# A change to a kernel

A Trainium2 kernel in raw Bass. Each change is traced through the code before it is run; then its result is given, and at the end why.

## The inputs

From the reference program:

~~~python
kernel_name = 'mk_conv_attn_hybrid_d2_conv_nchw128_r4_3943ef'
~~~

The reference program's inputs, by name, type and shape:

~~~text
x: float32 [16, 32, 16, 16]
L0_conv_weight_comp: float32 [32, 169]
L0_conv_kpe: float32 [1, 1, 51, 51]
L1_attn_Wq: float32 [32, 32]
L1_attn_bq: float32 [32]
L1_attn_Wk: float32 [32, 32]
L1_attn_bk: float32 [32]
L1_attn_Wv: float32 [32, 32]
L1_attn_bv: float32 [32]
L1_attn_Wo: float32 [32, 32]
L1_attn_bo: float32 [32]
L1_attn_Ws: float32 [32, 1]
L1_attn_bs: float32 [1]
L1_ffn_ffn_w1: float32 [33, 19, 32, 128]
L1_ffn_ffn_b1: float32 [33, 19, 128]
L1_ffn_ffn_w2: float32 [33, 19, 128, 32]
L1_ffn_ffn_b2: float32 [33, 19, 32]
L1_ffn_wq: float32 [33, 19, 32, 32]
L1_ffn_wk: float32 [33, 19, 32, 32]
L1_ffn_wv: float32 [33, 19, 32, 32]
L1_ffn_wo: float32 [33, 19, 32, 32]
L1_ffn_attn_mask: bool [33, 19]
L1_ffn_ffn_mask: bool [33, 19]
~~~

## The kernel

This version passes the check below. Parts that the changes do not touch are left out, as marked.

~~~python
import numpy as np
import concourse.bass as bass
from concourse import mybir
from contextlib import ExitStack
F32 = mybir.dt.float32
BF16 = mybir.dt.bfloat16
I32 = mybir.dt.int32
U32 = mybir.dt.uint32
U8 = mybir.dt.uint8
U16 = mybir.dt.uint16
ALU = mybir.AluOpType
ACT = mybir.ActivationFunctionType
AX = mybir.AxisListType
P = 128
B, C, HW = 16, 32, 16
S = HW * HW
NH = S // P
NG = B * C // P
GB = B // NG
KS = 51
R = KS // 2
YH = P // HW
NE = 3 * YH
NQ = 9
# ... lines 25 to 27 left out
NCK = C // C8
NB = 2 * HW - 1
NOPS, NSTEPS, HID = 19, 33, 128
SCALE = float(np.float32(1.0 / np.sqrt(C)))
DECAY = float(np.exp(np.float32(-0.1)))
NEG = -1e30
FLOOR = -1e29
NONE = 4 * NSTEPS
CG = C // GB
LIF_ITERS = 10
LIF_BLOCKS = -(-S // LIF_ITERS)
def group_of(o):
    a = abs(o)
    q = 0
    for n, c in enumerate([0, 1, 2, 4, 8]):
        if c <= a:
            q = n
    return 4 + (q if o >= 0 else -q)
def constants():
    ident = np.eye(P, dtype=np.float32)
    blk = np.zeros((P, NG, C), np.float32)
    for q in range(GB):
        blk[q * C:(q + 1) * C, q, :] = 1
    col = np.zeros((P, NG, B), np.float32)
    for g in range(NG):
        for q in range(GB):
            col[q * C:(q + 1) * C, g, g * GB + q] = 1
    rows = np.arange(P)
    same = (rows[:, None] // 32 == rows[None, :] // 32) & (rows[:, None] % B == rows[None, :] % B)
    pick = np.zeros((P, GB, B), np.float32)
    for q in range(GB):
        for b in range(B):
            pick[q * 32 + b, q, b] = 1
    stepcode = np.zeros((P, NSTEPS), np.float32)
    stepcode[:NOPS] = 4.0 * np.arange(NSTEPS - 1, -1, -1) - NONE
    rank = np.tile(NOPS - np.arange(NOPS, dtype=np.float32), (P, 1))
    c = {"constf": np.concatenate([blk.reshape(P, -1), col.reshape(P, -1), same.astype(np.float32),
                                   pick.reshape(P, -1), stepcode, rank], axis=1)}
    i = np.arange(S)[:, None]
    j = np.arange(S)[None, :]
    ok = ((j <= i) & (j >= i - 32)) | (j % 16 == 0) | (j < 4)
# ... lines 69 to 72 left out
def build(nc, d):
    with ExitStack() as ctx:
        def sb(name, shape, dt=F32):
            return ctx.enter_context(nc.sbuf_tensor(name, shape, dt))
        def sem(name):
            return ctx.enter_context(nc.semaphore(name))
        constf = sb("constf", [P, NG * C + NG * B + P + GB * B + NSTEPS + NOPS])
        ident = sb("ident", [P, P])[:, :]
        at = [0]
        def part(t, n):
            a = t[:, at[0]:at[0] + n]
            at[0] += n
            return a
        blk = part(constf, NG * C)
        colsel = part(constf, NG * B)
        pairs = part(constf, P)
        pick = part(constf, GB * B)
        stepcode = part(constf, NSTEPS)[0:NOPS, :]
        rank = part(constf, NOPS)[0:1, :]
        ones256 = sb("ones256", [P, P])
        onesb = sb("onesb", [B, P], BF16)
        maskc = sb("maskc", [P, NH, S])
        eps = sb("eps", [P, 1])
        xin = sb("xin", [P, NH, B, C])
        xrev = sb("xrev", [P, NH, B, C])
        xcc = sb("xcc", [P, C, NH, B])
        sqc = sb("sqc", [P, C, NH, B])
        wx = sb("wx", [P, NCK, NQ, HW])
        filt = sb("filt", [P, NCK, NB, HW])
# ... lines 102 to 104 left out
        convr = sb("convr", [P, CG, S])
        vhalf = sb("vhalf", [P, CG])
        stdv = sb("stdv", [P, CG])
        rstd = sb("rstd", [P, CG])
        tok = sb("tok", [P, NH, B, C])
# ... lines 110 to 117 left out
        table = sb("table", [1, 1])
# ... lines 119 to 126 left out
        NPB, NTB = 3, 2 * GB
# ... lines 128 to 140 left out
        wvl, wor, bvc = wl2[:, 0:GB * C], wl2[:, GB * C:GB * C + C], wl2[:, GB * C + C:GB * C + C + 1]
# ... lines 142 to 147 left out
        wvo = sb("wvo", [P, P])
        bvo = sb("bvo", [P, C])
# ... lines 150 to 171 left out
        NWA = 2 * GB * C + 2 * C
# ... lines 173 to 177 left out
        tabd = nc.dram_tensor("step_table", [NOPS, NSTEPS + 1], I32)
        psum = ctx.enter_context(nc.psum_tensor("bank", [P, 8 * 512], F32))
        bank = [psum[:, i * 512:(i + 1) * 512] for i in range(8)]
        s_xrev, s_xin, s_id, s_cf, s_mask, s_wx, s_kx, s_wl1, s_wl2, s_tabl = (sem(n) for n in (
            "reversed_x_loaded", "x_loaded", "identity_loaded", "constf_loaded", "mask_loaded", "filter_weights_loaded", "kpe_loaded",
            "attn_weights_loaded", "attn_value_weights_loaded", "step_masks_loaded"))
# ... lines 184 to 186 left out
        s_zero = sem("pool_constants_written")
        s_filtD, s_filtP = sem("filter_rows_by_dve"), sem("filter_rows_by_pool")
        s_toep, s_toepA, s_toepD = sem("toeplitz_in_psum"), sem("toeplitz_copied_by_act"), sem("toeplitz_copied_by_dve")
        s_mean, s_xc, s_sq, s_vh, s_vhs, s_vp, s_std, s_rstd = (sem(n) for n in (
            "mean_in_psum", "x_centred", "x_squared", "half_vars_in_psum", "half_vars_copied", "vars_in_psum",
            "deviation_ready", "rstd_ready"))
        s_conv, s_convA, s_convD = sem("conv_in_psum"), sem("conv_scaled_by_act"), sem("conv_scaled_by_dve")
# ... lines 194 to 198 left out
        s_task, s_da, s_dd = sem("task_in_psum"), sem("task_drained_by_act"), sem("task_drained_by_dve")
# ... lines 200 to 205 left out
        block = ctx.enter_context(nc.Block())
        def wait(eng, s, base, k):
            if type(base) is int and base + k <= 0:
                return
            eng.wait_ge(s, base + k)
        RING = 3
        SCORES = (0, 1, 4)
        AHEAD = len(SCORES)
        TBANK = (4, 0, 7)
        TRING = len(TBANK)
        CBANK = (1, 2, 1, 2)
        NT = NE // 4
        WARM = 20
        TOEP = "AD" * (NE // 2)
        CONVT = "DA"
        PRE = "A" + "A" + "AD" + "A" + "AAAA" + "AAAA" + "AAAA" + "D"
        ATTY = "AAAA"
        YTOK = "AA"
        H0 = "AA" + "AD"
        LPRE = "ADAD" + "ADAD"
        FF = "ADAD" + "ADAD" + "ADAD"
        K_CONVT = 0
        K_WVO = K_CONVT + len(CONVT)
        K_PRE = K_WVO + 2
        K_CUR = K_PRE + NH
        K_Q = K_CUR + 1
        K_V = K_Q + 2 * NG
        K_CNT = K_V + NG
        K_ATT = K_CNT + 1
        K_YTOK = K_ATT + len(ATTY)
        K_H0 = K_YTOK + len(YTOK)
        STATIC = CONVT + PRE + ATTY + YTOK + H0
        assert K_H0 + len(H0) == len(STATIC) and K_ATT == len(CONVT + PRE)
        LATT = LPRE + ATTY
        SPARE = 7
        MAIN = B - GB + 1
        LATTF = LPRE + ATTY[:NG - 1] + FF[:GB] + "A" + FF[GB:]
        K_HF = len(LPRE) + NG - 1
        HBANK = ((0, 1, 4, 2), (5, 6, 7, 3))
        ZBANK = (1, 4, 2, 5)
        PBANK = (6, 7)
        def count(who, owners):
            return sum(o == who for o in owners)
        class Tasks:
            def __init__(self, owners, at=0, a=0, d=0):
                self.owners, self.at, self.a, self.d = owners, at, a, d
            def bank(self, k):
                return bank[8 - RING + k % RING]
            def fill_wait(self, pe, k):
                if k >= RING:
                    who = self.owners[k - RING]
                    n = count(who, self.owners[:k - RING + 1])
                    wait(pe, s_da if who == "A" else s_dd, self.a if who == "A" else self.d, n)
                elif k == 0:
                    wait(pe, s_da, self.a, 0)
                    wait(pe, s_dd, self.d, 0)
            def filled(self, eng, k):
                wait(eng, s_task, self.at, k + 1)
            def drained(self, eng, k):
                wait(eng, s_da, self.a, count("A", self.owners[:k]))
                wait(eng, s_dd, self.d, count("D", self.owners[:k]))
        st = Tasks(STATIC)
        def rep(ap, n):
            p, m = ap.shape
            return ap.unsqueeze(1).broadcast_to([p, n, m])
        def flat(ap):
            names = "abcd"[:len(ap.shape) - 1]
            return ap.rearrange(f"p {' '.join(names)} -> p ({' '.join(names)})")
        def filter_rows(ck, eng, tensor_tensor, done):
            eng.wait_ge(s_wx, 16)
            eng.wait_ge(s_kx, 16)
            a = 0
            for i in range(NQ):
                n = sum(group_of(k - HW + 1) == i for k in range(NB))
                tensor_tensor(filt[:, ck, a:a + n, :], kx[:, a:a + n, :],
                              wx[:, ck, i:i + 1, :].broadcast_to([P, n, HW]), ALU.add).then_inc(done, 1)
                a += n
        def toep_block(n):
            ck, i = divmod(n, NT)
            src = bank[TBANK[n % TRING]].rearrange("p (e x c) -> p c e x", e=4, x=HW)
            return toep[:, ck * C8:(ck + 1) * C8, NE - 4 - 4 * i:NE - 4 * i, :], src
        def next_step(eng, step, reg_r, reg_op, reg_code):
            r = eng.snap(reg_r) + 1
            eng.wait_ge(s_op, r)
            eng.reg_alu(reg_r, reg_r, 1, ALU.add)
            eng.reg_load(reg_op, opi[0:1, 0:1])
            op = eng.snap(reg_op, min_val=0, max_val=NOPS - 1)
            eng.reg_load(reg_code, tab[0:1, bass.ds(op * (NSTEPS + 1) + (NSTEPS - 1) - step, 1)])
        @block.sync
        def _(sp):
            sp.dma_start(flat(wx[:, :, :, :]), d["wx"]).then_inc(s_wx, 16)
            sp.dma_start(flat(xrev[:, :, :, :]).rearrange("p (h n) -> p h n", h=NH),
                         d["xrev"].rearrange("(h p) n -> p h n", p=P)).then_inc(s_xrev, 16)
            sp.dma_start(constf[:, :], d["constf"]).then_inc(s_cf, 16)
            sp.dma_start(wl1[:, :], d["wl1"]).then_inc(s_wl1, 16)
            sp.dma_start(wl2[:, :], d["wl2"]).then_inc(s_wl2, 16)
            sp.dma_start(flat(xin[:, :, :, :]).rearrange("p (h n) -> p h n", h=NH),
                         d["xtok"].rearrange("(h p) n -> p h n", p=P)).then_inc(s_xin, 16)
            sp.dma_start(masks8[:, :, :], d["masks"]).then_inc(s_tabl, 16)
            sp.dma_start(flat(maskc[:, :, :]), d["maskc"]).then_inc(s_mask, 16)
            sp.wait_ge(s_tabi, 1)
            sp.dma_start(tabd[:, :], tabi[:, :]).then_inc(s_tabmove, 16)
# ... lines 308 to 343 left out
            sp.wait_ge(s_out, 32)
        def attention_pool(pool, reg_att=None):
            for b in range(B):
                if reg_att is None:
                    pool.wait_ge(s_ri, b + 1)
                else:
                    att = pool.snap(reg_att) + 1
                    pool.wait_ge(s_ri, att)
                    pool.reg_alu(reg_att, reg_att, 1, ALU.add)
                for ih in range(NH):
                    last = nc.gpsimd.tensor_scalar(prob[b % NPB][:, ih, :], prob[b % NPB][:, ih, :], einv[:, b, ih:ih + 1], 1.0,
                                                   ALU.mult, ALU.mult)
                last.then_inc(s_Pn, 1)
        @block.gpsimd
        def _(pool):
            nc.gpsimd.memset(ones256[:, :], 1.0 / S).then_inc(s_zero, 1)
            nc.gpsimd.memset(eps[:, :], 1e-5).then_inc(s_zero, 1)
            nc.gpsimd.memset(onesb[:, :], 1.0).then_inc(s_zero, 1)
            nc.gpsimd.memset(dsum[:, :], 0.0).then_inc(s_zero, 1)
            nc.gpsimd.memset(qz[:, :, :], 0.0).then_inc(s_zero, 1)
            for ck in (2, 3):
                filter_rows(ck, pool, nc.gpsimd.tensor_tensor, s_filtP)
            wait(pool, s_da, 0, count("A", STATIC[:K_PRE]))
            pool.wait_ge(s_cf, 16)
            nc.gpsimd.tensor_tensor(bdv[:, :], wvo[:, :], blk, ALU.mult).then_inc(s_bdv, 1)
            for g in range(NG):
                wait(pool, s_da, 0, count("A", STATIC[:K_V + g + 1]))
                for h in range(NH):
                    vg = v[:, h, g * GB:(g + 1) * GB, :]
                    nc.gpsimd.tensor_tensor(vg, vg, rep(bvo[:, :], GB), ALU.add).then_inc(s_vb, 1)
            attention_pool(pool)
            reg_att = pool.alloc_register("pool_att")
# ... lines 376 to 393 left out
        def product_pe(pe, t, k, lhsT, rhs, cols):
            t.fill_wait(pe, k)
            pe.matmul(t.bank(k)[:, 0:cols], lhsT, rhs, start=True, stop=True).then_inc(s_task, 1)
        def turn_pe(pe, base, b):
            wait(pe, s_Pn, base, b + 1)
            if b >= 2:
                wait(pe, s_PT, base, b - 1)
            for jh in range(NH):
                for ih in range(NH):
                    mm = pe.transpose(bank[2 + b % 2][:, jh * S + ih * P:jh * S + (ih + 1) * P],
                                      prob[b % NPB][:, ih, jh * P:(jh + 1) * P], ident)
            mm.then_inc(s_T, 1)
# ... lines 406 to 419 left out
            def scores(b):
                if b >= AHEAD:
                    wait(pe, s_P, base, b - AHEAD + 1)
                if not masked and b % GB == 0:
                    t.drained(pe, b // GB + 1)
                for ih in range(NH):
                    mm = pe.matmul(bank[SCORES[b % AHEAD]][:, ih * S:(ih + 1) * S], qz[:, b, ih * P:(ih + 1) * P],
                                   keys[:, b // GB, :], start=True, stop=True)
                mm.then_inc(s_S, 1)
# ... lines 429 to 442 left out
        def _(pe):
            def keep_clock(n):
                for h in range(NH + 1):
                    if h:
                        pe.wait_ge(s_lnc, NH * n + h)
                    for i in range(SPARE):
                        pe.matmul(bank[0], ident[:, 0:P // 2].bitcast(BF16), constf[:, 0:2 * P].bitcast(BF16), start=True, stop=True)
            pe.wait_ge(s_zero, 1)
            for i in range(WARM):
                pe.matmul(bank[0][:, 0:2 * P], ones256[:, 0:P // 2].bitcast(BF16), ones256[:, :].bitcast(BF16), start=True, stop=True)
            def toeplitz(ck):
                for i in range(NT):
                    n = ck * NT + i
                    done = NQ * (ck % 2) + 1 + group_of(4 * i + 3 + YH - 1 - 15)
                    pe.wait_ge(s_filtD if ck < 2 else s_filtP, done)
                    if n >= TRING:
                        pe.wait_ge(s_toepA if TOEP[n - TRING] == "A" else s_toepD, count(TOEP[n - TRING], TOEP[:n - TRING + 1]))
                    for u in range(4):
                        a0 = 4 * i + 3 - u
                        mm = pe.transpose(bank[TBANK[n % TRING]][:, u * P:(u + 1) * P], flat(filt[:, ck, a0:a0 + YH, :]), ident)
                    mm.then_inc(s_toep, 1)
            def convolve(j):
                for who, s in (("A", s_toepA), ("D", s_toepD)):
                    pe.wait_ge(s, count(who, TOEP[:(j + 1) * NT]))
                if j >= 2:
                    pe.wait_ge(s_convA if j % 2 == 0 else s_convD, 1)
                for cg in (2 * j, 2 * j + 1):
                    for hi in range(NH):
                        for q in range(GB):
                            c = cg * GB + q
                            if hi == 0:
                                left, rows = flat(xcc[:, c, :, :]), NH * B
                            else:
                                left, rows = xcc[:, c, 1, :], B
                            mm = pe.matmul(bank[CBANK[j]][q * 32:q * 32 + rows, (cg % 2) * S:(cg % 2 + 1) * S], left,
                                           flat(toep[:, c, (1 - hi) * YH:(3 - hi) * YH, :]), start=(hi == 0), stop=(hi == 1),
                                           tile_position=(0, q * 32))
                mm.then_inc(s_conv, 1)
            def to_tokens(j):
                pe.wait_ge(s_convA if j % 2 == 0 else s_convD, j // 2 + 1)
                for h in range(NH):
                    for cg in (2 * j, 2 * j + 1):
                        mm = pe.matmul(st.bank(K_CONVT + h)[:, cg * GB * B:(cg + 1) * GB * B], convr[:, cg, h * P:(h + 1) * P], pick,
                                       start=(h == 0 and cg == 0), stop=(cg == CG - 1))
                    if j == CG // 2 - 1:
                        mm.then_inc(s_task, 1)
            pe.wait_ge(s_id, 16)
            toeplitz(0)
            pe.wait_ge(s_xrev, 16)
            for h in range(NH):
                mm = pe.matmul(bank[3], ones256[:, :], flat(xrev[:, h, :, :]), start=(h == 0), stop=(h == NH - 1))
            mm.then_inc(s_mean, 1)
            toeplitz(1)
            pe.wait_ge(s_xin, 16)
            pe.matmul(st.bank(K_CONVT + 1)[:, :], ident, xin[:, 1, :, :].rearrange("p b c -> p c b"), start=True, stop=False)
            pe.wait_ge(s_xc, NH)
            convolve(0)
            toeplitz(2)
            pe.wait_ge(s_sq, 2)
            for cg in range(CG):
                mm = pe.matmul(bank[3][:, cg:cg + 1], flat(sqc[:, cg * GB:(cg + 1) * GB, :, :]), ones256[:, 0:1],
                               start=True, stop=True)
            mm.then_inc(s_vh, 1)
            convolve(1)
            pe.wait_ge(s_vhs, 1)
            pe.wait_ge(s_cf, 16)
            pe.matmul(bank[3][:, CG:2 * CG], pairs, vhalf[:, :], start=True, stop=True).then_inc(s_vp, 1)
            toeplitz(3)
            to_tokens(0)
            convolve(2)
# ... lines 513 to 515 left out
            to_tokens(3)
            def transposed(k, src, h):
                st.fill_wait(pe, k)
                for g in range(NG):
                    mm = pe.transpose(st.bank(k)[:, g * P:(g + 1) * P], flat(src[:, h, g * GB:(g + 1) * GB, :]), ident)
                mm.then_inc(s_task, 1)
            def values(t, k, src, g, w):
                t.fill_wait(pe, k)
                for h in range(NH):
                    mm = pe.matmul(t.bank(k)[:, h * P:(h + 1) * P], src[:, g, h * P:(h + 1) * P], w, start=True, stop=True)
                mm.then_inc(s_task, 1)
            pe.wait_ge(s_wl2, 16)
            product_pe(pe, st, K_WVO, wvl, rep(wor, NG), P)
            product_pe(pe, st, K_WVO + 1, bvc.broadcast_to([C, P]), wor, C)
            keep_clock(0)
            for h in range(NH):
                pe.wait_ge(s_ln, h + 1)
# ... lines 533 to 536 left out
            for g in range(NG):
                mm = pe.matmul(st.bank(K_CUR)[0:B, 0:S], wsb[:, g, :], xt[:, g, :], start=(g == 0), stop=(g == NG - 1))
            mm.then_inc(s_task, 1)
            for g in range(NG):
                product_pe(pe, st, K_Q + g, bdq[:, :], xt[:, g, :], S)
# ... lines 542 to 580 left out
            def weight_products(into=PBANK):
                pe.reg_alu(reg_next, reg_code, 2, ALU.bitwise_and)
                with pe.If(pe.snap(reg_next) != 0):
                    pe.reg_alu(reg_loads, reg_r, 16, ALU.mult)
                    loads = pe.snap(reg_loads)
                    pe.wait_ge(s_wA, loads)
                    for i in range(2):
                        pe.matmul(bank[into[i]][:, 0:P], wa[:, i * GB * C:(i + 1) * GB * C],
                                  rep(wa[:, (2 * GB + i) * C:(2 * GB + i + 1) * C], NG), start=True, stop=True).then_inc(s_wp, 1)
# ... lines 590 to 608 left out
                    def all_values():
                        for g in range(NG):
                            values(t, NG + g, hT, g, bdv[:, :])
                    attention_pe(pe, att, t, len(LPRE), hT, False, all_values)
                def count_tasks(owners, attended):
                    if attended:
                        pe.reg_alu(reg_wp, reg_wp, 2, ALU.add)
                        pe.reg_alu(reg_att, reg_att, B, ALU.add)
                    pe.reg_alu(reg_task, reg_task, len(owners), ALU.add)
                    pe.reg_alu(reg_da, reg_da, count("A", owners), ALU.add)
                    pe.reg_alu(reg_dd, reg_dd, count("D", owners), ALU.add)
                def hidden(t, k0, gp):
                    for q in range(GB):
                        rows = slice(q * C, (q + 1) * C)
                        pe.matmul(bank[HBANK[gp][q]][:, :], w1r[rows, :], flat(hT[rows, 2 * gp:2 * gp + 2, :]),
                                  start=True, stop=True, tile_position=(q * C, 0)).then_inc(s_task, 1)
# ... lines 625 to 679 left out
        def drain_y(act, t, k0, g, dst):
            t.filled(act, k0 + g)
            nc.scalar.activation(dst[:, g, :], t.bank(k0 + g)[:, 0:S], ACT.Copy).then_inc(s_da, 1)
        def attention_act(act, base, t, k0, dst, masked, meanwhile=None):
# ... lines 684 to 697 left out
        def _(act):
            act.dma_start(flat(kx[:, :, :]), d["kx"]).then_inc(s_kx, 16)
            act.dma_start(ident, d["identf"]).then_inc(s_id, 16)
            def ln_act(n, copy_tok):
                for h in range(NH):
                    act.wait_ge(s_lnc, NH * n + h + 1)
                    nc.scalar.activation(sq[:, h, :, :], xc[:, h, :, :], ACT.Square).then_inc(s_lns, 1)
                    if h == 0:
                        copy_tok(0)
                for h in range(NH):
                    hb = slice(h * B, (h + 1) * B)
                    act.wait_ge(s_lnv, NH * n + h + 1)
                    nc.scalar.activation(dev[:, hb], var[:, hb], ACT.Sqrt, bias=eps[:, :], scale=1.0 / C).then_inc(s_lnd, 1)
                    if h == 0:
                        copy_tok(1)
            def copy_toep(ck):
                for n in range(ck * NT, (ck + 1) * NT, 2):
                    act.wait_ge(s_toep, n + 1)
                    dst, src = toep_block(n)
                    nc.scalar.activation(dst, src, ACT.Copy).then_inc(s_toepA, 1)
            def scale_conv(j):
                act.wait_ge(s_conv, j + 1)
                for cg in (2 * j, 2 * j + 1):
                    cp = nc.scalar.activation(convr[:, cg, :], bank[CBANK[j]][:, (cg % 2) * S:(cg % 2 + 1) * S], ACT.Copy,
                                              scale=rstd[:, cg:cg + 1])
                cp.then_inc(s_convA, 1)
            copy_toep(0)
            copy_toep(1)
            act.wait_ge(s_xc, NH)
            for i in range(2):
                cs = slice(i * C // 2, (i + 1) * C // 2)
                nc.scalar.activation(flat(sqc[:, cs, :, :]), flat(xcc[:, cs, :, :]), ACT.Square).then_inc(s_sq, 1)
            copy_toep(2)
            act.wait_ge(s_vh, 1)
            nc.scalar.activation(vhalf[:, :], bank[3][:, 0:CG], ACT.Copy).then_inc(s_vhs, 1)
            act.wait_ge(s_zero, 3)
            act.wait_ge(s_vp, 1)
            nc.scalar.activation(stdv[:, :], bank[3][:, CG:2 * CG], ACT.Sqrt, bias=eps[:, :]).then_inc(s_std, 1)
            act.wait_ge(s_rstd, 1)
            scale_conv(0)
            copy_toep(3)
            scale_conv(2)
            def copy(t, k, dst, src):
                t.filled(act, k)
                nc.scalar.activation(dst, src, ACT.Copy).then_inc(s_da, 1)
            def copy_conv_residual(h):
                if h == 1:
                    copy(st, K_CONVT + h, tok[:, h, :, :], st.bank(K_CONVT + h)[:, :].rearrange("p (c b) -> p b c", b=B))
            ln_act(0, copy_conv_residual)
            copy(st, K_WVO, wvo[:, :], st.bank(K_WVO)[:, 0:P])
            copy(st, K_WVO + 1, bvo[:, :], st.bank(K_WVO + 1)[:, 0:C])
            def copy_half(k, h, dst):
                copy(st, k, dst[:, :, h * P:(h + 1) * P], st.bank(k)[:, :].rearrange("p (g s) -> p g s", g=NG))
            copy_half(K_PRE, 0, xt)
            act.wait_ge(s_wl1, 16)
            st.filled(act, K_CUR)
            nc.scalar.activation(cur[:, :], st.bank(K_CUR)[0:B, 0:S], ACT.Identity, bias=bsr[0:B, :]).then_inc(s_da, 1)
            act.wait_ge(s_zero, 5)
            act.wait_ge(s_bd, 1)
            for g in range(NG):
                k = K_Q + g
                st.filled(act, k)
                for q in range(GB):
                    rows = slice(q * C, (q + 1) * C)
                    cp = nc.scalar.activation(qz[rows, g * GB + q, :], st.bank(k)[rows, 0:S], ACT.Identity,
                                              bias=bqs[rows, :], scale=SCALE)
                cp.then_inc(s_da, 1)
            for g in range(NG):
                k = K_Q + NG + g
                st.filled(act, k)
                nc.scalar.activation(kt[:, g, :], st.bank(k)[:, 0:S], ACT.Identity, bias=bkr).then_inc(s_da, 1)
            def copy_values(t, k, g):
                t.filled(act, k)
                nc.scalar.activation(v[:, :, g * GB:(g + 1) * GB, :].rearrange("p h b c -> p h (b c)"),
                                     t.bank(k)[:, 0:S].rearrange("p (h n) -> p h n", h=NH), ACT.Copy).then_inc(s_da, 1)
# ... lines 773 to 848 left out
        def _(dve):
            chain = {"base": 0, "n": 0}
            def link(ins):
                chain["n"] += 1
                ins.then_inc(s_dve, 1)
                dve.wait_ge(s_dve, chain["base"] + chain["n"])
            def copy_toep(ck):
                for n in range(ck * NT + 1, (ck + 1) * NT, 2):
                    dve.wait_ge(s_toep, n + 1)
                    dst, src = toep_block(n)
                    nc.vector.tensor_copy(dst, src).then_inc(s_toepD, 1)
            def scale_conv(j):
                dve.wait_ge(s_conv, j + 1)
                for cg in (2 * j, 2 * j + 1):
                    cp = nc.vector.tensor_scalar(convr[:, cg, :], bank[CBANK[j]][:, (cg % 2) * S:(cg % 2 + 1) * S],
                                                 rstd[:, cg:cg + 1], None, ALU.mult)
                cp.then_inc(s_convD, 1)
            for ck in (0, 1):
                filter_rows(ck, dve, nc.vector.tensor_tensor, s_filtD)
            copy_toep(0)
            dve.wait_ge(s_xrev, 16)
            dve.wait_ge(s_mean, 1)
            for h in range(NH):
                nc.vector.tensor_tensor(xcc[:, :, h, :].rearrange("p c b -> p b c"), xrev[:, h, :, :],
                                        bank[3].rearrange("p (b c) -> p b c", b=B), ALU.subtract).then_inc(s_xc, 1)
            copy_toep(1)
            copy_toep(2)
            dve.wait_ge(s_std, 1)
            nc.vector.reciprocal(rstd[:, :], stdv[:, :]).then_inc(s_rstd, 1)
            dve.wait_ge(s_rstd, 1)
            scale_conv(1)
            copy_toep(3)
            dve.wait_ge(s_cf, 16)
            dve.wait_ge(s_wl1, 16)
            blk3 = blk.rearrange("p (g c) -> p g c", g=NG)
            nc.vector.tensor_tensor(bdq[:, :].rearrange("p (g c) -> p g c", g=NG), rep(wqr, NG), blk3, ALU.mult)
            nc.vector.tensor_tensor(bdk[:, :].rearrange("p (g c) -> p g c", g=NG), rep(wkr, NG), blk3, ALU.mult)
            nc.vector.tensor_scalar(bqs[:, :], bqr, SCALE, None, ALU.mult)
            nc.vector.tensor_scalar(flat(wsb[:, :, :]), colsel, wsr, None, ALU.mult).then_inc(s_bd, 1)
            nc.vector.memset(dec[1][:, :], DECAY)
            nc.vector.memset(dec[0][:, :], DECAY)
# ... lines 890 to 900 left out
            def argmax_op(values):
                link(nc.vector.tensor_reduce(top[:, :], values, AX.X, ALU.max))
                link(nc.vector.scalar_tensor_tensor(hit[:, :], values, top[:, :], rank, ALU.is_ge, ALU.mult))
                link(nc.vector.tensor_reduce(top[:, :], hit[:, :], AX.X, ALU.max))
                nc.vector.tensor_scalar(opi[:, :], top[:, :], -1.0, float(NOPS), ALU.mult, ALU.add).then_inc(s_op, 1)
            def pick_op(r):
                dve.wait_ge(s_row, r)
                dve.wait_ge(s_seen, r)
                link(nc.vector.tensor_copy(row[:, :], bank[0][0:1, 0:C]))
                argmax_op(row[:, 0:NOPS])
            def layernorm(n, residual):
                for h in range(NH):
                    hb = slice(h * B, (h + 1) * B)
                    t = residual(h)
                    link(nc.vector.tensor_reduce(mu[:, hb], t, AX.X, ALU.add))
                    link(nc.vector.tensor_scalar(mu[:, hb], mu[:, hb], -1.0 / C, None, ALU.mult))
                    nc.vector.tensor_tensor(xc[:, h, :, :], t, mu[:, hb].unsqueeze(2).broadcast_to([P, B, C]),
                                            ALU.add).then_inc(s_lnc, 1)
                    if (n, h) == (1, 0):
                        dve.wait_ge(s_lnc, NH * n + 1)
                        argmax_op(xc[0:1, 0, 0, 0:NOPS])
                for h in range(NH):
                    dve.wait_ge(s_lns, NH * n + h + 1)
                    nc.vector.tensor_reduce(var[:, h * B:(h + 1) * B], sq[:, h, :, :], AX.X, ALU.add).then_inc(s_lnv, 1)
                for h in range(NH):
                    hb = slice(h * B, (h + 1) * B)
                    dve.wait_ge(s_lnd, NH * n + h + 1)
                    link(nc.vector.reciprocal(inv[:, hb], dev[:, hb]))
                    nc.vector.tensor_tensor(xh[:, h, :, :], xc[:, h, :, :], inv[:, hb].unsqueeze(2).broadcast_to([P, B, C]),
                                            ALU.mult).then_inc(s_ln, 1)
            dve.wait_ge(s_xin, 16)
            def conv_residual(h):
                conv = st.bank(K_CONVT + h)[:, :].rearrange("p (c b) -> p b c", b=B)
                st.filled(dve, K_CONVT + h)
                if h == 1:
                    return conv
                nc.vector.tensor_tensor(tok[:, h, :, :], xin[:, h, :, :], conv, ALU.add).then_inc(s_dd, 1)
                wait(dve, s_dd, 0, count("D", STATIC[:K_CONVT + 1]))
                return tok[:, h, :, :]
            layernorm(0, conv_residual)
            def copy_half(k, h, dst):
                st.filled(dve, k)
                nc.vector.tensor_copy(dst[:, :, h * P:(h + 1) * P],
                                      st.bank(k)[:, :].rearrange("p (g s) -> p g s", g=NG)).then_inc(s_dd, 1)
            def block_diagonal(dst, src, scale):
                return nc.vector.scalar_tensor_tensor(dst[:, :], src, scale, blk, ALU.mult, ALU.mult)
            copy_half(K_PRE + 1, 1, xt)
            wait(dve, s_da, 0, count("A", STATIC[:K_CUR + 1]))
            dve.wait_ge(s_zero, 4)
            def sweeps():
                for i in range(LIF_ITERS):
                    link(nc.vector.tensor_tensor_scan(mem[:, :], dec[i % 2][:, 0:S], cur[:, :], 0.0, ALU.mult, ALU.add))
                    link(nc.vector.tensor_scalar(dec[1 - i % 2][:, 1:S + 1], mem[:, :], 1.0, DECAY, ALU.is_lt, ALU.mult))
                link(nc.vector.tensor_tensor(diff[:, :], dec[0][:, 0:S], dec[1][:, 0:S], ALU.not_equal))
                link(nc.vector.tensor_reduce(dsum[0:B, 0:1], diff[:, :], AX.X, ALU.max))
                link(nc.vector.transpose(dsumT[:, :], dsum[:, :]))
                link(nc.vector.tensor_reduce(dmax[:, :], dsumT[0:1, :], AX.X, ALU.max))
                link(nc.vector.tensor_copy(unsettled[:, :], dmax[:, :]))
# ... lines 959 to 978 left out
            def row_max(base, b, masked):
                wait(dve, s_S, base, b + 1)
                if masked:
                    for ih in range(NH):
                        m = nc.vector.tensor_tensor_reduce(minus[b % AHEAD][:, ih, :], bank[SCORES[b % AHEAD]][:, ih * S:(ih + 1) * S],
                                                           negm[:, ih, :], -1.0, -FLOOR, ALU.add, ALU.min, nmax[:, b, ih:ih + 1])
                else:
                    m = nc.vector.tensor_reduce(nmax[:, b, :], bank[SCORES[b % AHEAD]][:, :].rearrange("p (h j) -> p h j", h=NH),
                                                AX.X, ALU.max, negate=True)
                m.then_inc(s_nm, 1)
            def invert(base, b, masked):
                wait(dve, s_P, base, b + 1)
                if masked:
                    link(nc.vector.tensor_scalar(esum[:, b, :], esum[:, b, :], 1e-30, None, ALU.max))
                nc.vector.reciprocal(einv[:, b, :], esum[:, b, :]).then_inc(s_ri, 1)
            def copy_probT(base, b):
                wait(dve, s_T, base, b + 1)
                nc.vector.tensor_copy(flat(probT[b % NTB]), bank[2 + b % 2][:, :]).then_inc(s_PT, 1)
# ... lines 997 to 1015 left out
            def attention_rest(base, b, masked):
                if b + 1 < B:
                    invert(base, b + 1, masked)
                copy_probT(base, b)
# ... lines 1020 to 1022 left out
            def attention_residual(h):
                st.filled(dve, K_YTOK + h)
                return st.bank(K_YTOK + h)[:, :].rearrange("p (b c) -> p b c", b=B)
# ... lines 1026 to 1045 left out
            def place_weights(q, r):
                rows = slice(q * C, (q + 1) * C)
                if q == 0:
                    ffa, ffd = dve.snap(reg_ffa), dve.snap(reg_ffd)
                    dve.wait_ge(s_da, ffa)
                    dve.wait_ge(s_dd, ffd)
                    dve.wait_ge(s_wA, r * 16)
                    dve.wait_ge(s_wF, r * 16)
                nc.vector.tensor_copy(w1r[rows, :], wa[:, NWA:NWA + HID])
                if q == GB - 1:
                    nc.vector.tensor_copy(wfs[:, :], wf[:, :]).then_inc(s_w1z, 1)
            def place_next():
                dve.reg_alu(reg_next, reg_code, 3, ALU.bitwise_and)
                with dve.If(dve.snap(reg_next) == 1):
                    r = dve.snap(reg_r)
                    for q in range(GB):
                        place_weights(q, r)
            copy_half(K_H0 + NH + 1, 1, hT)
            def weight_diagonals(of=PBANK):
                dve.reg_alu(reg_next, reg_code, 2, ALU.bitwise_and)
                with dve.If(dve.snap(reg_next) != 0):
                    wp = dve.snap(reg_wp)
                    for i, (diagonal, scale) in enumerate(((bda, SCALE), (bdv, 1.0))):
                        dve.wait_ge(s_wp, wp + (i + 1))
                        block_diagonal(diagonal, bank[of[i]][:, 0:P], scale).then_inc(s_bd2, 1)
                    dve.reg_alu(reg_wp, reg_wp, 2, ALU.add)
# ... lines 1072 to 1088 left out
                    def copy_values(g):
                        t.filled(dve, NG + g)
                        nc.vector.tensor_copy(v[:, :, g * GB:(g + 1) * GB, :].rearrange("p h b c -> p h (b c)"),
                                              t.bank(NG + g)[:, 0:S].rearrange("p (h n) -> p h n", h=NH)).then_inc(s_dd, 1)
                    attention_dve(att, False, copy_values, lambda q: place_weights(q, r))
                def count_tasks(owners, attended):
                    dve.reg_alu(reg_c, reg_c, chain["n"], ALU.add)
                    if attended:
                        dve.reg_alu(reg_att, reg_att, B, ALU.add)
                    dve.reg_alu(reg_task, reg_task, len(owners), ALU.add)
                    dve.reg_alu(reg_da, reg_da, count("A", owners), ALU.add)
                    dve.reg_alu(reg_dd, reg_dd, count("D", owners), ALU.add)
# ... lines 1101 to 1148 left out
def kernel(**inputs):
# ... lines 1150 to 1156 left out
    def swapped(a):
        return _np.swapaxes(a, -1, -2)
    def tok(a):
        return a.reshape(B, C, S).transpose(2, 0, 1).reshape(S, B * C)
    def down(a):
        return _np.tile(a.reshape(1, -1), (P, 1))
    def reps(a):
        return _np.tile(a.reshape(C, -1), (GB, 1))
# ... lines 1165 to 1171 left out
    arrays = {
# ... lines 1173 to 1177 left out
        "wl2": _np.concatenate([_np.tile(at["Wv"].T, (1, GB)), at["Wo"], at["bv"].reshape(C, 1)], axis=1),
        "wa": _np.concatenate([_np.tile(swapped(ff["wq"]), (1, 1, GB)), _np.tile(swapped(ff["wv"]), (1, 1, GB)),
                               swapped(ff["wk"]), ff["wo"], ff["ffn_w1"]], axis=2),
        "wf": _np.concatenate([ff["ffn_w2"], ff["ffn_b1"][:, :, None], _np.tile(ff["ffn_b2"], (1, GB))[:, :, None]], axis=2),
# ... lines 1182 to 1186 left out
    for name, a in arrays.items():
        a = arrays[name] = _np.ascontiguousarray(a)
        d[name] = nc.dram_tensor(name + "_dram", a.shape, _mybir.dt.from_np(a.dtype), kind="ExternalInput").ap()
    d["out"] = nc.dram_tensor("out_dram", (B * C, S), _mybir.dt.float32, kind="ExternalOutput").ap()
# ... lines 1191 to 1194 left out
~~~

## The check

Each version is built for the chip and then run in the instruction-level simulator with its race detector on. The run must end, and the outputs must be finite and agree with the reference within bounds. A version can fail by a data race, a semaphore race, a deadlock, NaN or inf, wrong values, a read of memory that it has not written, or a refusal by the build. The simulator fills memory that was never written with NaN and refuses most reads of bytes that still belong to an earlier tile.

## Change 1, to the kernel above

~~~diff
--- before.py
+++ after.py
@@ -211,13 +211,16 @@
         RING = 3
         SCORES = (0, 1, 4)
         AHEAD = len(SCORES)
-        TBANK = (4, 0, 7)
-        TRING = len(TBANK)
-        CBANK = (1, 2, 1, 2)
         NT = NE // 4
+        TBANK = [(0, 1, 5, 7, 6)[n % 5] for n in range(3 * NT)] + [(0, 1, 5, 7)[n % 4] for n in range(NT)]
+        STATS = 4
+        CBANK = (2, 3, 2, 3)
+        TOKENS = (4, 6)
+        WVO = (bank[0], bank[1])
+        SPAREB = bank[2]
         WARM = 20
-        TOEP = "AD" * (NE // 2)
-        CONVT = "DA"
+        TOEP = "AADADA" + "ADAADA" + "ADADAD" + "ADADAD"
+        CONVT = "DD"
         PRE = "A" + "A" + "AD" + "A" + "AAAA" + "AAAA" + "AAAA" + "D"
         ATTY = "AAAA"
         YTOK = "AA"
@@ -282,7 +285,7 @@
                 a += n
         def toep_block(n):
             ck, i = divmod(n, NT)
-            src = bank[TBANK[n % TRING]].rearrange("p (e x c) -> p c e x", e=4, x=HW)
+            src = bank[TBANK[n]].rearrange("p (e x c) -> p c e x", e=4, x=HW)
             return toep[:, ck * C8:(ck + 1) * C8, NE - 4 - 4 * i:NE - 4 * i, :], src
         def next_step(eng, step, reg_r, reg_op, reg_code):
             r = eng.snap(reg_r) + 1
@@ -361,7 +364,7 @@
             nc.gpsimd.memset(onesb[:, :], 1.0).then_inc(s_zero, 1)
             nc.gpsimd.memset(dsum[:, :], 0.0).then_inc(s_zero, 1)
             nc.gpsimd.memset(qz[:, :, :], 0.0).then_inc(s_zero, 1)
-            for ck in (2, 3):
+            for ck in (1, 2, 3):
                 filter_rows(ck, pool, nc.gpsimd.tensor_tensor, s_filtP)
             wait(pool, s_da, 0, count("A", STATIC[:K_PRE]))
             pool.wait_ge(s_cf, 16)
@@ -446,26 +449,31 @@
                     if h:
                         pe.wait_ge(s_lnc, NH * n + h)
                     for i in range(SPARE):
-                        pe.matmul(bank[0], ident[:, 0:P // 2].bitcast(BF16), constf[:, 0:2 * P].bitcast(BF16), start=True, stop=True)
+                        pe.matmul(SPAREB, ident[:, 0:P // 2].bitcast(BF16), constf[:, 0:2 * P].bitcast(BF16), start=True, stop=True)
             pe.wait_ge(s_zero, 1)
             for i in range(WARM):
                 pe.matmul(bank[0][:, 0:2 * P], ones256[:, 0:P // 2].bitcast(BF16), ones256[:, :].bitcast(BF16), start=True, stop=True)
             def toeplitz(ck):
                 for i in range(NT):
                     n = ck * NT + i
-                    done = NQ * (ck % 2) + 1 + group_of(4 * i + 3 + YH - 1 - 15)
-                    pe.wait_ge(s_filtD if ck < 2 else s_filtP, done)
-                    if n >= TRING:
-                        pe.wait_ge(s_toepA if TOEP[n - TRING] == "A" else s_toepD, count(TOEP[n - TRING], TOEP[:n - TRING + 1]))
+                    done = 1 + group_of(4 * i + 3 + YH - 1 - 15)
+                    if ck == 0:
+                        pe.wait_ge(s_filtD, done)
+                    else:
+                        pe.wait_ge(s_filtP, NQ * (ck - 1) + done)
+                    if TBANK[n] in TBANK[:n]:
+                        last = max(m for m in range(n) if TBANK[m] == TBANK[n])
+                        pe.wait_ge(s_toepA if TOEP[last] == "A" else s_toepD, count(TOEP[last], TOEP[:last + 1]))
                     for u in range(4):
                         a0 = 4 * i + 3 - u
-                        mm = pe.transpose(bank[TBANK[n % TRING]][:, u * P:(u + 1) * P], flat(filt[:, ck, a0:a0 + YH, :]), ident)
+                        mm = pe.transpose(bank[TBANK[n]][:, u * P:(u + 1) * P], flat(filt[:, ck, a0:a0 + YH, :]), ident)
                     mm.then_inc(s_toep, 1)
             def convolve(j):
                 for who, s in (("A", s_toepA), ("D", s_toepD)):
                     pe.wait_ge(s, count(who, TOEP[:(j + 1) * NT]))
                 if j >= 2:
-                    pe.wait_ge(s_convA if j % 2 == 0 else s_convD, 1)
+                    pe.wait_ge(s_convA, j - 1)
+                    pe.wait_ge(s_convD, j - 1)
                 for cg in (2 * j, 2 * j + 1):
                     for hi in range(NH):
                         for q in range(GB):
@@ -479,34 +487,33 @@
                                            tile_position=(0, q * 32))
                 mm.then_inc(s_conv, 1)
             def to_tokens(j):
-                pe.wait_ge(s_convA if j % 2 == 0 else s_convD, j // 2 + 1)
+                pe.wait_ge(s_convA, j + 1)
+                pe.wait_ge(s_convD, j + 1)
                 for h in range(NH):
                     for cg in (2 * j, 2 * j + 1):
-                        mm = pe.matmul(st.bank(K_CONVT + h)[:, cg * GB * B:(cg + 1) * GB * B], convr[:, cg, h * P:(h + 1) * P], pick,
-                                       start=(h == 0 and cg == 0), stop=(cg == CG - 1))
+                        mm = pe.transpose(psum[:, TOKENS[h] * 512 + cg * P:TOKENS[h] * 512 + (cg + 1) * P],
+                                          convr[:, cg, h * P:(h + 1) * P], ident)
                     if j == CG // 2 - 1:
                         mm.then_inc(s_task, 1)
             pe.wait_ge(s_id, 16)
             toeplitz(0)
             pe.wait_ge(s_xrev, 16)
             for h in range(NH):
-                mm = pe.matmul(bank[3], ones256[:, :], flat(xrev[:, h, :, :]), start=(h == 0), stop=(h == NH - 1))
+                mm = pe.matmul(bank[STATS], ones256[:, :], flat(xrev[:, h, :, :]), start=(h == 0), stop=(h == NH - 1))
             mm.then_inc(s_mean, 1)
             toeplitz(1)
-            pe.wait_ge(s_xin, 16)
-            pe.matmul(st.bank(K_CONVT + 1)[:, :], ident, xin[:, 1, :, :].rearrange("p b c -> p c b"), start=True, stop=False)
             pe.wait_ge(s_xc, NH)
             convolve(0)
-            toeplitz(2)
             pe.wait_ge(s_sq, 2)
             for cg in range(CG):
-                mm = pe.matmul(bank[3][:, cg:cg + 1], flat(sqc[:, cg * GB:(cg + 1) * GB, :, :]), ones256[:, 0:1],
+                mm = pe.matmul(bank[STATS][:, cg:cg + 1], flat(sqc[:, cg * GB:(cg + 1) * GB, :, :]), ones256[:, 0:1],
                                start=True, stop=True)
             mm.then_inc(s_vh, 1)
-            convolve(1)
+            toeplitz(2)
             pe.wait_ge(s_vhs, 1)
             pe.wait_ge(s_cf, 16)
-            pe.matmul(bank[3][:, CG:2 * CG], pairs, vhalf[:, :], start=True, stop=True).then_inc(s_vp, 1)
+            pe.matmul(bank[STATS][:, CG:2 * CG], pairs, vhalf[:, :], start=True, stop=True).then_inc(s_vp, 1)
+            convolve(1)
             toeplitz(3)
             to_tokens(0)
             convolve(2)
@@ -525,8 +532,8 @@
                     mm = pe.matmul(t.bank(k)[:, h * P:(h + 1) * P], src[:, g, h * P:(h + 1) * P], w, start=True, stop=True)
                 mm.then_inc(s_task, 1)
             pe.wait_ge(s_wl2, 16)
-            product_pe(pe, st, K_WVO, wvl, rep(wor, NG), P)
-            product_pe(pe, st, K_WVO + 1, bvc.broadcast_to([C, P]), wor, C)
+            pe.matmul(WVO[0][:, 0:P], wvl, rep(wor, NG), start=True, stop=True).then_inc(s_task, 1)
+            pe.matmul(WVO[1][:, 0:C], bvc.broadcast_to([C, P]), wor, start=True, stop=True).then_inc(s_task, 1)
             keep_clock(0)
             for h in range(NH):
                 pe.wait_ge(s_ln, h + 1)
@@ -711,39 +718,37 @@
                     if h == 0:
                         copy_tok(1)
             def copy_toep(ck):
-                for n in range(ck * NT, (ck + 1) * NT, 2):
-                    act.wait_ge(s_toep, n + 1)
-                    dst, src = toep_block(n)
-                    nc.scalar.activation(dst, src, ACT.Copy).then_inc(s_toepA, 1)
+                for n in range(ck * NT, (ck + 1) * NT):
+                    if TOEP[n] == "A":
+                        act.wait_ge(s_toep, n + 1)
+                        dst, src = toep_block(n)
+                        nc.scalar.activation(dst, src, ACT.Copy).then_inc(s_toepA, 1)
             def scale_conv(j):
                 act.wait_ge(s_conv, j + 1)
-                for cg in (2 * j, 2 * j + 1):
-                    cp = nc.scalar.activation(convr[:, cg, :], bank[CBANK[j]][:, (cg % 2) * S:(cg % 2 + 1) * S], ACT.Copy,
-                                              scale=rstd[:, cg:cg + 1])
-                cp.then_inc(s_convA, 1)
+                nc.scalar.activation(convr[:, 2 * j, :], bank[CBANK[j]][:, 0:S], ACT.Copy, scale=rstd[:, 2 * j:2 * j + 1]).then_inc(s_convA, 1)
+            act.wait_ge(s_zero, 2)
+            nc.scalar.activation(table[:, :], eps[0:1, :], ACT.Sqrt)
             copy_toep(0)
             copy_toep(1)
             act.wait_ge(s_xc, NH)
             for i in range(2):
                 cs = slice(i * C // 2, (i + 1) * C // 2)
                 nc.scalar.activation(flat(sqc[:, cs, :, :]), flat(xcc[:, cs, :, :]), ACT.Square).then_inc(s_sq, 1)
+            act.wait_ge(s_vh, 1)
+            nc.scalar.activation(vhalf[:, :], bank[STATS][:, 0:CG], ACT.Copy).then_inc(s_vhs, 1)
             copy_toep(2)
-            act.wait_ge(s_vh, 1)
-            nc.scalar.activation(vhalf[:, :], bank[3][:, 0:CG], ACT.Copy).then_inc(s_vhs, 1)
-            act.wait_ge(s_zero, 3)
             act.wait_ge(s_vp, 1)
-            nc.scalar.activation(stdv[:, :], bank[3][:, CG:2 * CG], ACT.Sqrt, bias=eps[:, :]).then_inc(s_std, 1)
+            nc.scalar.activation(stdv[:, :], bank[STATS][:, CG:2 * CG], ACT.Sqrt, bias=eps[:, :]).then_inc(s_std, 1)
             act.wait_ge(s_rstd, 1)
             scale_conv(0)
+            scale_conv(1)
             copy_toep(3)
             scale_conv(2)
+            scale_conv(3)
             def copy(t, k, dst, src):
                 t.filled(act, k)
                 nc.scalar.activation(dst, src, ACT.Copy).then_inc(s_da, 1)
-            def copy_conv_residual(h):
-                if h == 1:
-                    copy(st, K_CONVT + h, tok[:, h, :, :], st.bank(K_CONVT + h)[:, :].rearrange("p (c b) -> p b c", b=B))
-            ln_act(0, copy_conv_residual)
+            ln_act(0, lambda h: None)
             copy(st, K_WVO, wvo[:, :], st.bank(K_WVO)[:, 0:P])
             copy(st, K_WVO + 1, bvo[:, :], st.bank(K_WVO + 1)[:, 0:C])
             def copy_half(k, h, dst):
@@ -853,31 +858,32 @@
                 ins.then_inc(s_dve, 1)
                 dve.wait_ge(s_dve, chain["base"] + chain["n"])
             def copy_toep(ck):
-                for n in range(ck * NT + 1, (ck + 1) * NT, 2):
-                    dve.wait_ge(s_toep, n + 1)
-                    dst, src = toep_block(n)
-                    nc.vector.tensor_copy(dst, src).then_inc(s_toepD, 1)
+                for n in range(ck * NT, (ck + 1) * NT):
+                    if TOEP[n] == "D":
+                        dve.wait_ge(s_toep, n + 1)
+                        dst, src = toep_block(n)
+                        nc.vector.tensor_copy(dst, src).then_inc(s_toepD, 1)
             def scale_conv(j):
                 dve.wait_ge(s_conv, j + 1)
-                for cg in (2 * j, 2 * j + 1):
-                    cp = nc.vector.tensor_scalar(convr[:, cg, :], bank[CBANK[j]][:, (cg % 2) * S:(cg % 2 + 1) * S],
-                                                 rstd[:, cg:cg + 1], None, ALU.mult)
-                cp.then_inc(s_convD, 1)
-            for ck in (0, 1):
+                nc.vector.tensor_scalar(convr[:, 2 * j + 1, :], bank[CBANK[j]][:, S:2 * S],
+                                        rstd[:, 2 * j + 1:2 * j + 2], None, ALU.mult).then_inc(s_convD, 1)
+            for ck in (0,):
                 filter_rows(ck, dve, nc.vector.tensor_tensor, s_filtD)
             copy_toep(0)
             dve.wait_ge(s_xrev, 16)
             dve.wait_ge(s_mean, 1)
             for h in range(NH):
                 nc.vector.tensor_tensor(xcc[:, :, h, :].rearrange("p c b -> p b c"), xrev[:, h, :, :],
-                                        bank[3].rearrange("p (b c) -> p b c", b=B), ALU.subtract).then_inc(s_xc, 1)
+                                        bank[STATS].rearrange("p (b c) -> p b c", b=B), ALU.subtract).then_inc(s_xc, 1)
             copy_toep(1)
             copy_toep(2)
             dve.wait_ge(s_std, 1)
             nc.vector.reciprocal(rstd[:, :], stdv[:, :]).then_inc(s_rstd, 1)
             dve.wait_ge(s_rstd, 1)
+            scale_conv(0)
             scale_conv(1)
             copy_toep(3)
+            scale_conv(2)
             dve.wait_ge(s_cf, 16)
             dve.wait_ge(s_wl1, 16)
             blk3 = blk.rearrange("p (g c) -> p g c", g=NG)
@@ -930,12 +936,10 @@
                                             ALU.mult).then_inc(s_ln, 1)
             dve.wait_ge(s_xin, 16)
             def conv_residual(h):
-                conv = st.bank(K_CONVT + h)[:, :].rearrange("p (c b) -> p b c", b=B)
+                conv = psum[:, TOKENS[h] * 512:(TOKENS[h] + 2) * 512].rearrange("p (c r) -> p r c", c=C)[:, 0:B, :]
                 st.filled(dve, K_CONVT + h)
-                if h == 1:
-                    return conv
                 nc.vector.tensor_tensor(tok[:, h, :, :], xin[:, h, :, :], conv, ALU.add).then_inc(s_dd, 1)
-                wait(dve, s_dd, 0, count("D", STATIC[:K_CONVT + 1]))
+                wait(dve, s_dd, 0, count("D", STATIC[:K_CONVT + h + 1]))
                 return tok[:, h, :, :]
             layernorm(0, conv_residual)
             def copy_half(k, h, dst):
~~~

### Trace

**Step 1. Hunks in order.**
- Constants: `TBANK` becomes a 24-entry list. `STATS = 4`, `CBANK = (2, 3, 2, 3)`, `TOKENS = (4, 6)`, `WVO = (bank[0], bank[1])` and `SPAREB = bank[2]` are added or altered. `TOEP` gets new owners and `CONVT = "DD"`.
- `toep_block`: indexes `TBANK[n]`.
- Pool: builds filter rows for ck 1, 2, 3 on `s_filtP`.
- PE `keep_clock`, `toeplitz`, `convolve`: filler goes to bank 2, reuse waits go by last use of the bank, and both conv semaphores are awaited.
- PE `to_tokens`: transposes into banks 4-7. Statistics go to bank 4, the `xin` identity matmul goes, and the order changes.
- PE WVO: two matmuls write `WVO[0]` and `WVO[1]`.
- ACT: copies follow `TOEP`, half of each conv bank is scaled, a `table` Sqrt is added, and `copy_conv_residual` goes.
- DVE: copies follow `TOEP`, the other half of each conv bank is scaled, and the residual reads both token banks for both h.

**Step 2. Toeplitz ring.** YH=8, NE=24, NT=6, so n runs 0..23. `TBANK` is 0,1,5,7,6 repeated for n<18, then 0,1,5,7,0,1.
- n=5 reuses bank 0 after n=0 (A, `s_toepA`≥1).
- n=9 reuses bank 6 after n=4 (D, second D).
- n=12 reuses bank 5 after n=7 (D).
- n=18 reuses bank 0 after n=15 (D), n=21 reuses bank 7 after n=13 (D), and n=23 reuses bank 1 after n=19 (D).

The line `last = max(m for m in range(n) if TBANK[m] == TBANK[n])` finds each of these. `TOEP` has 24 letters, and both engines filter on it, so every block is copied exactly once.

**Step 3. Filter counts.** DVE raises `s_filtD` to 9 for ck 0. Pool raises `s_filtP` to 9, 18, 27 for ck 1, 2, 3. PE waits on `NQ * (ck - 1) + done`, with `done` within 1..9. The totals match.

**Step 4. Do the queues lock up?** PE order is toeplitz(0), mean, toeplitz(1), convolve(0), vh, toeplitz(2), vp, convolve(1), toeplitz(3), tokens(0), convolve(2). ACT takes vhalf before `copy_toep(2)`, and PE issues vh before toeplitz(2). n=17 needs copy 12 (A), which ACT reaches after vhalf. ACT and DVE both run scale_conv(0) and (1) before copy_toep(3), and convolve(1) precedes toeplitz(3) on PE. n=22 needs ACT's copy 18, reached after scale_conv(1). No cycle shows. DVE's scale_conv(3) is not printed; it presumably stands in lines 890 to 900, where the old DVE code also needed one.

**Step 5. Bank 4 reuse.** DVE reads the mean there and raises `s_xc` to 2, which PE awaits before vh. ACT reads cols 0:8, and PE awaits `s_vhs` before vp. to_tokens(0) awaits `s_convA`≥1, which ACT raises after reading stdv. ScalarE is strict FIFO, so bank 4 is free. For bank 6 the last toeplitz is n=14 (A), copied before scale_conv(0). Banks 5 and 7 are written for cg≥4 only, first by to_tokens(2), which awaits both semaphores ≥3; those follow copy_toep(3) on both engines.

**Step 6. Conv banks.** convolve(2) awaits A≥1 and D≥1, so bank 2 is drained. convolve(3) awaits 2 and 2, so bank 3 is drained. ACT reads `bank[CBANK[j]][:, 0:S]` and DVE reads `[:, S:2 * S]` of the same bank, both awaiting only `s_conv`, with no edge between them. The Trainium skill's PSUM page says that two engines on one bank and quadrant collide on hardware, read against read included. The bytes are disjoint and both accesses are reads. Whether the check's race detector treats this pair as a bank conflict is not settled by the lines, so B stays possible.

**Step 7. Token layout.** Transpose cg puts convr partition q*32+r in column cg*128+q*32+r, that is (cg*4+q)*32+r = c*32+r. The view `"p (c r) -> p r c"` with c=32 gives r=32, and `[:, 0:B, :]` takes the rows that `pick` used to take. All 128 convr partitions are written, because hi=0 covers 32 rows per q. The view spans two banks; the skill's advanced page allows one instruction to read several banks. Adding `xin` on DVE for h=1 replaces the removed identity matmul, and `dve.wait_ge(s_xin, 16)` stands ahead.

**Step 8. Table Sqrt.** `act.wait_ge(s_zero, 2)` covers ones256 and eps. `table` is a declared [1,1] buffer. The removed wait for 3 covered eps for stdv, and 2 still covers it.

**Step 9. WVO: who reads banks 0 and 1?** PE now writes `WVO[0][:, 0:P]` and `WVO[1][:, 0:C]`, banks 0 and 1. ACT's unchanged lines are `copy(st, K_WVO, wvo[:, :], st.bank(K_WVO)[:, 0:P])` and `copy(st, K_WVO + 1, bvo[:, :], st.bank(K_WVO + 1)[:, 0:C])`. K_WVO = len("DD") = 2. `Tasks.bank` returns `bank[8 - RING + k % RING]`, that is bank[5 + k%3]. So k=2 gives bank 7 and k=3 gives bank 5. Neither `Tasks.bank` nor these copies is altered.

Bank 7 columns 0:128 hold the transpose for h=1, cg=4. Bank 5 columns 0:32 hold h=0, cg=4, q=0. ACT therefore fills `wvo` and `bvo` with convolution outputs instead of the weight product Wv·Wo and its bias.

**Step 10. Is that read a race or an unwritten read first?** `t.filled` awaits `s_task`≥3 and ≥4; the token transposes were issued earlier on PE, whose matmuls complete in program order. DVE read banks 4-7 before `s_lnv`, which ACT awaited in `ln_act`. The next PE writers are k=5 (bank 7), awaiting `s_da`≥1, and k=6 (bank 5), awaiting `s_da`≥2; both follow the ACT copies. k=4 (bank 6) awaits `s_dd`≥2, after the h=1 residual. The misplaced reads are ordered, and their data is written and finite.

**Step 11. Consequence.** Pool forms `bdv` as `wvo * blk`, and `values` multiplies the tokens by it. `bvo` is added to `v`. The first attention's values, and the residual stream after it, are wrong on every schedule. Nothing later rebuilds this attention's `wvo`.

**Step 12. Remaining places.** PE's writes to banks 0 and 1 for WVO follow convolve(3)'s presumed wait for all 24 copies; its call is in left-out lines, but to_tokens(3)'s wait on scale_conv(3) implies it. The bank-2 filler of `keep_clock(0)` follows to_tokens(3), after both drains. Any later `keep_clock` calls are unseen.

**Step 13. Weighing.** The certain fault is the mismatch between PE's `WVO` banks and ACT's `st.bank(K_WVO)` reads, giving finite wrong weights. The shared conv-bank reads of step 6 would come earlier if the detector counts read against read, but that is only possible. The forecast is wrong values.

Verdict before the run: it gives wrong values (chance of passing: 3 in 100).

### Result

The version failed with a data race.

~~~text
PsumBankConflict: PSUM bank conflict (core 0): DVE READ(bank) and the earlier Activation READ(bank) both use PSUM bank 2, partitions 0-31, and nothing orders them: the earlier instruction is Activation instruction #19 and engine DVE is only synchronized with Activation instructions through #18.
Prior Instruction I-1663 : ACT Activation wait:S[conv_in_psum]>=1 out=[dt.float32@convr_set:[[2048, 128], [1, 256]]] in=[dt.float32@bank_set+1024:[[4096, 128], [1, 256]], 0, dt.float32@rstd_set:[[8, 128], [1, 1]], 0] func=ActivationFunctionType.Copy  update:S[conv_scaled_by_act]++1
Current Instruction I-2176 : DVE TensorScalarPtr wait:S[conv_in_psum]>=1 out=[dt.float32@convr_set+256:[[2048, 128], [1, 256]]] in=[dt.float32@bank_set+1280:[[4096, 128], [1, 256]], dt.float32@rstd_set+1:[[8, 128], [1, 1]]] op0=AluOpType.mult reverse0=False op1=AluOpType.bypass reverse1=False apply_transpose=False is_tensor_scalar_addr=False is_scalar_tensor_tensor=False is_tensor_tensor_scan=False negate_second_output=False  update:S[conv_scaled_by_dve]++1
~~~

## Trying a fix

Step 6 of the trace found this pair: ACT #19 reads bank 2 at element 1024 and DVE I-2176 reads it at 1280, both after only `conv_in_psum` >= 1. DVE needs `s_convA` >= j + 1 first. Step 9's mismatch also remains: two copies must read `WVO`.

~~~diff
--- before.py
+++ after.py
@@ -750,6 +750,6 @@
                 nc.scalar.activation(dst, src, ACT.Copy).then_inc(s_da, 1)
             ln_act(0, lambda h: None)
-            copy(st, K_WVO, wvo[:, :], st.bank(K_WVO)[:, 0:P])
-            copy(st, K_WVO + 1, bvo[:, :], st.bank(K_WVO + 1)[:, 0:C])
+            copy(st, K_WVO, wvo[:, :], WVO[0][:, 0:P])
+            copy(st, K_WVO + 1, bvo[:, :], WVO[1][:, 0:C])
             def copy_half(k, h, dst):
                 copy(st, k, dst[:, :, h * P:(h + 1) * P], st.bank(k)[:, :].rearrange("p (g s) -> p g s", g=NG))
@@ -866,4 +866,5 @@
             def scale_conv(j):
                 dve.wait_ge(s_conv, j + 1)
+                dve.wait_ge(s_convA, j + 1)
                 nc.vector.tensor_scalar(convr[:, 2 * j + 1, :], bank[CBANK[j]][:, S:2 * S],
                                         rstd[:, 2 * j + 1:2 * j + 2], None, ALU.mult).then_inc(s_convD, 1)
~~~

Each DVE read of a conv bank now follows ACT's read, and PE still awaits both before rewriting. ACT's `scale_conv(j)` never awaits DVE's `scale_conv(j)`, so no cycle appears; `scale_conv(3)` on DVE is likely in left-out lines. The ACT copies of banks 0 and 1 precede `s_da` >= 3, which PE awaits at k = 7 before the scores. The main remaining risk is an unseen `keep_clock` call writing bank 2, or another fault hidden behind the first. Chance of passing: 82 in 100.

The patched version passed the check.

The run confirms that the patched version passes the simulator's check; it was not run on a chip. The wait cures the fault: DVE's read of each conv bank now follows ACT's, in one of the two orders that would do. It gives up the overlap of the two drains on one bank, which the rule does not allow within one quadrant. The `WVO` hunk follows from the code, but no run tested it alone. The forecast's `scale_conv(3)` on DVE rests on left-out lines.

## Why change 1 failed

The rule is per bank and quadrant, reads included, so disjoint columns do not excuse two unordered drains. The older kernel was safe by ownership: ACT drained bank 1 and DVE bank 2.

A chip could return wrong data: the Trainium skill's PSUM page measured ScalarE read with VectorE read, disjoint columns included, raising `PSUM_COLLISION` when the streams overlap, with mostly wrong data. This kernel was not run on one.

The trace in hindsight. Step 6 named the exact pair, then left it open: whether the detector treats it as a conflict "is not settled by the lines". The PSUM rule it had just cited counts read against read, so the unordered pair should have been taken as a fault. Step 13 then ranked it "only possible" behind the weight fault, though the missing edge holds on every schedule and is met earlier.

Step 6 also said both sides await "only `s_conv`". `act.wait_ge(s_rstd, 1)` and `dve.wait_ge(s_rstd, 1)` precede them, but neither orders one drain against the other. The words "both after only `conv_in_psum` >= 1" in the section on the fix need the same correction.

Steps 9 to 11 hold by the code, but the first run stopped before that mismatch could show. No run had it without the bank conflict, so its outcome is not run.

To carry over. When a change lets ScalarE and VectorE both access one PSUM bank in the same 32-partition quadrant, look for a chain of semaphore waits, in either direction, that orders the two accesses; disjoint columns and read-only access do not replace it.
